# A change to a kernel

A Trainium2 kernel in raw Bass. Each change is traced through the code before it is run; then its result is given, and at the end why.

## The inputs

From the reference program:

~~~python
kernel_name = 'mk_gnn_resnorm_d1_gnn_r8_859a8e'
_drawn_inputs = setup_inputs
def setup_inputs(seed: int=0):
    np.random.seed(seed)
    _w = jnp.asarray
    def _rec_inputs():
        import jax
        import jax.numpy as jnp
        _gk = jax.random.key(seed)
        x = -0.0003713 + 1 * jax.random.normal(jax.random.fold_in(_gk, 1), (12500, 128), jnp.float32)
        src = jax.random.randint(jax.random.fold_in(_gk, 2), (200000,), 0, 12500, jnp.int32)
        dst = jax.random.randint(jax.random.fold_in(_gk, 3), (200000,), 0, 12500, jnp.int32)
        _o = jnp.argsort(dst, stable=True)
        src = src[_o]
        dst = dst[_o]
        edge_type_8 = jax.random.randint(jax.random.fold_in(_gk, 12), (200000,), 0, 8, jnp.int32)
        return (x, src, dst, edge_type_8)
    x, src, dst, edge_type_8 = _rec_inputs()
    def _L0_gnn_setup():
        import jax, jax.numpy as jnp
        import numpy as np
        N_NODES = 12500
        N_EDGES = 200000
        HIDDEN = 128
        N_REL = 8
        N_BASES = 8
        N_LAYERS = 2
        def _rgcn_conv(x, src, dst, et, basis, comp, root, bias):
            W = jnp.einsum('rb,bio->rio', comp, basis)
            xw = jnp.einsum('ni,rio->nro', x, W)
            msgs = xw[src, et]
            seg = dst * N_REL + et
            summed = jax.ops.segment_sum(msgs, seg, num_segments=N_NODES * N_REL)
            cnt = jax.ops.segment_sum(jnp.ones((msgs.shape[0],), x.dtype), seg, num_segments=N_NODES * N_REL)
            mean = summed / jnp.maximum(cnt, 1.0)[:, None]
            agg = mean.reshape(N_NODES, N_REL, HIDDEN).sum(axis=1)
            return agg + x @ root + bias
        key = jax.random.key(seed)
        ks = jax.random.split(key, 8)
        x = jax.random.normal(ks[0], (N_NODES, HIDDEN), dtype=jnp.float32)
        edge_index = jax.random.randint(ks[1], (2, N_EDGES), 0, N_NODES, dtype=jnp.int64)
        edge_type = jax.random.randint(ks[2], (N_EDGES,), 0, N_REL, dtype=jnp.int64)
        s = 1.0 / np.sqrt(HIDDEN)
        basis = jax.random.normal(ks[3], (N_LAYERS, N_BASES, HIDDEN, HIDDEN), dtype=jnp.float32) * s
        comp = jax.random.normal(ks[4], (N_LAYERS, N_REL, N_BASES), dtype=jnp.float32) * (1.0 / np.sqrt(N_BASES))
        root = jax.random.normal(ks[5], (N_LAYERS, HIDDEN, HIDDEN), dtype=jnp.float32) * s
        bias = jnp.zeros((N_LAYERS, HIDDEN), dtype=jnp.float32)
        return {'x': x, 'edge_index': edge_index, 'edge_type': edge_type, 'basis': basis, 'comp': comp, 'root': root, 'bias': bias}
    _L0_gnn_all = _L0_gnn_setup()
    _L0_gnn_in = {k: v for k, v in _L0_gnn_all.items() if k in ('basis', 'comp', 'root', 'bias')}
    del _L0_gnn_all
    return {'x': x, 'src': src, 'dst': dst, 'edge_type_8': edge_type_8, 'L0_gnn_basis': _L0_gnn_in['basis'], 'L0_gnn_comp': _L0_gnn_in['comp'], 'L0_gnn_root': _L0_gnn_in['root'], 'L0_gnn_bias': _L0_gnn_in['bias']}
def setup_inputs(seed=0):
    import zlib
    import numpy as np
    out = dict(_drawn_inputs(seed))
    spreads = {'L0_gnn_bias': (0.0, 0.1)}
    factors = {}
    for name, (base, spread) in spreads.items():
        noise = np.random.default_rng([zlib.crc32(name.encode()), seed]).standard_normal(out[name].shape)
        drawn = base * np.exp(spread * noise) if base else spread * noise
        out[name] = jnp.asarray(drawn.astype(out[name].dtype))
    for name, factor in factors.items():
        out[name] = (out[name] * factor).astype(out[name].dtype)
    return out
~~~

## The kernel

This version passes the check below. Parts that the changes do not touch are left out, as marked.

~~~python
import numpy as np
import concourse.bass as bass
from concourse import mybir
from concourse.alu_op_type import AluOpType as ALU
from contextlib import ExitStack
F32 = mybir.dt.float32
I32 = mybir.dt.int32
BF16 = mybir.dt.bfloat16
ACT = mybir.ActivationFunctionType
P = 128
EPS = 1e-5
COUNT_BITS = 4095
TRUE_BY_SCHEDULE = "the schedule on the chip takes them from counts of tiles and windows, bounded by the shapes"
def build(nc, x, srcT, src_tail, etT, et_tail, dst_ends, dst, et, basis, comp, root, bias, out):
    N, H = x.shape
    E = dst.shape[0]
    LAYERS, RELS, BASES = comp.shape
    R = 128
    TILES = -(-E // R)
    FULL = E // R
    TAIL = E - FULL * R
    assert TAIL
    PACK = 5
    PACK_EDGES = PACK * R
    PACKS = -(-TILES // PACK)
    FULL_PACKS = E // PACK_EDGES
    assert FULL_PACKS == PACKS - 1
    PAD = PACKS * PACK_EDGES - E
    WIN = P
    WINDOWS = -(-N // WIN)
    TURN = 8
    TURNS = -(-(PACKS + WINDOWS - 1) // TURN)
    STEPS = TURNS * TURN
    GROUPS = -(-STEPS // P)
    RING = 100
    HALF = RING // 2
    FLIGHT = 20
    GROUP = 10
    LAG = RING - FLIGHT
    IN_RING = RING // PACK
    assert RING % PACK == 0
    ROUNDS = TILES // RING
    REST = TILES - ROUNDS * RING
    assert REST and ROUNDS >= 4 and HALF % GROUP == 0 and GROUP % PACK == 0
    ROWS = 125
    COLS = E // ROWS
    assert ROWS * COLS == E
    TROWS = -(-PACKS // P)
    TLAST = PACKS - (TROWS - 1) * P
    CH = 512
    CHUNKS = -(-N // CH)
    SPAN = 2
    assert SPAN * P >= P + WINDOWS
    BIG = 100000.0
    assert max(PACKS, STEPS + 1) <= COUNT_BITS
    NODE_TILES = -(-N // P)
    STAGES = 6
    HOTS = 4
    assert TURN % HOTS == 0
    def width(c):
        return min(CH, N - c * CH)
    def parts(c):
        return [(k, min(P, width(c) - k)) for k in range(0, width(c), P)]
    def pieces(c):
        whole = width(c) // P * P
        return [q for q in ((0, P, whole), (whole, width(c) - whole, H)) if q[1] and q[2]]
    keys = nc.dram_tensor("keys", (PACKS, PACK_EDGES), F32).ap()
    counts = nc.dram_tensor("counts", (PACKS, PACK_EDGES), F32).ap()
    products = [nc.dram_tensor(f"products{n}", (N * RELS, H), F32).ap() for n in range(LAYERS)]
    idxT = nc.dram_tensor("idxT", (R, TILES), I32).ap()
    step_pack = nc.dram_tensor("step_pack", (GROUPS * P, 2), I32).ap()
    step_col = nc.dram_tensor("step_col", (GROUPS * P, 1), I32).ap()
    pack_step = nc.dram_tensor("pack_step", (TROWS * P, 1), I32).ap()
    with ExitStack() as ctx:
        def sb(name, shape, dt=F32):
            return ctx.enter_context(nc.sbuf_tensor(name, shape, dt))
        def sem(name):
            return ctx.enter_context(nc.semaphore(name))
        hT = sb("hT", [P, N])
        aggT = sb("aggT", [P, (WINDOWS + 1) * WIN])
        ring = sb("ring", [P, RING * P])
        relnorm = sb("relnorm", [P, 2, PACK, STEPS])
        W = sb("W", [P, LAYERS, RELS * H])
        onehot = sb("onehot", [P, HOTS * PACK, P])
        S = sb("S", [P, 2, 8 * P])
        rows = sb("rows", [P, HOTS * PACK, P])
        misc = rows
        idx_rest = sb("idx_rest", [P, REST], I32)
        iota = misc[:, 0:SPAN, :].rearrange("p k c -> p (k c)")
        seg_order = sb("seg_order", [P, P])
        ident = sb("ident", [P, P])
        ones = misc[:, SPAN, :]
        compB = misc[:, SPAN + 1, 0:LAYERS * RELS * BASES]
        part = sb("part", [P, 1])
        step_no = sb("step_no", [P, GROUPS])
        tile_base = sb("tile_base", [P, TROWS])
        rootW = sb("rootW", [P, LAYERS, H])
        biasT = sb("biasT", [P, LAYERS])
        idx = sb("idx", [P, 2, HALF], I32)
        sched_i = sb("sched_i", [TROWS, P], I32)
        before = sb("before", [TROWS, TROWS])
        carry = sb("carry", [TROWS, 1])
        offT = sb("offT", [P, TROWS])
        one_dd = sb("one_dd", [P, TROWS, 3], BF16)
        dd = sb("dd", [P, TROWS])
        found = sb("found", [P, GROUPS, 3])
        tmpg = sb("tmpg", [P, 3, GROUPS])
        win128 = sb("win128", [P, GROUPS])
        idxg = sb("idxg", [P, GROUPS], I32)
        stile = sb("stile", [P, GROUPS, 2], I32)
        scol = sb("scol", [P, GROUPS], I32)
        first_last = sb("first_last", [P, 4])
        ends = misc[:, SPAN + 2, 0:2 * RELS]
        bounds = misc[:, SPAN + 2, 2 * RELS:6 * RELS]
        init = misc[:, SPAN + 2, 6 * RELS:8 * RELS]
        NB = 8
        stats = W[:, 0, 0:NB * 24].rearrange("p (q i k) -> p q i k", q=NB, k=6)
        moments = W[:, 0, NB * 24:NB * 32].rearrange("p (q i k) -> p q i k", q=NB, k=2)
        rstd = W[:, 0, NB * 32:NB * 44].rearrange("p (q k i) -> p q k i", q=NB, k=3)
        epsc = sb("epsc", [P, 1])
        bank = [ctx.enter_context(nc.psum_tensor(f"bank{i}", [P, 512], F32)) for i in range(8)]
        carry_psum, turned_psum = bank[3][0:TROWS, 256:257], bank[3][:, 264:264 + 2 * TROWS]
        seg_psum = bank[7][:, 0:P]
        a = 0
        def carve(n):
            nonlocal a
            v = aggT[0:ROWS, a:a + n]
            a += n
            return v
        dst_f = carve(COLS + 2)
        et_f = carve(COLS)
        keep = carve(COLS + 1)
        mine = carve(COLS)
        pair_f = aggT[0:ROWS, N - 2 * COLS:N]
        dst_i, et_i = dst_f.bitcast(I32), et_f.bitcast(I32)
        total = dst_f[:, 0:COLS]
        key, count = pair_f[:, 0:COLS], pair_f[:, COLS:2 * COLS]
        tile_nodes = aggT[0:TROWS, a:a + 2 * P].bitcast(I32).rearrange("p (k j) -> p k j", k=2)
        tile_win = aggT[0:TROWS, a + 2 * P:a + 4 * P].rearrange("p (k j) -> p k j", k=2)
        sched = aggT[0:TROWS, a + 4 * P:a + 8 * P].rearrange("p (k j) -> p k j", k=4)
        assert a + 8 * P <= N - 2 * COLS
        spare = relnorm[:, :, :, :].rearrange("p t k s -> p (t k s)")
        stage = ring[:, 0:STAGES * RELS * H].rearrange("p (s c) -> p s c", s=STAGES)
        at = STAGES * RELS * H
        mask = ring[:, at:at + TROWS * SPAN * P // 2].bitcast(BF16).rearrange("p (b s) -> p b s", b=TROWS)
        at += TROWS * SPAN * P // 2
        ones_bf = ring[:, at:at + P // 2].bitcast(BF16)
        at += P // 2
        src_all = ring[:, at:at + TILES].bitcast(I32)
        et_all = ring[:, at + TILES:at + 2 * TILES].bitcast(I32)
        assert at + 2 * TILES <= RING * P
        diag = spare[:, 0:8 * P].rearrange("p (k c) -> p k c", c=P)
        at = 8 * P
        boundT = spare[0:RELS, at:at + 4 * P].rearrange("p (k c) -> p k c", k=4)
        runT = spare[0:RELS, at + 4 * P:at + 8 * P].rearrange("p (k c) -> p k c", k=4)
        assert at + 8 * P <= 2 * PACK * STEPS
        basis_sb = onehot[:, 0:LAYERS * BASES, :].rearrange("p (l b) o -> p l b o", l=LAYERS)
        x_in = S[:, :, :].rearrange("p a (b c) -> p (a b) c", b=2)
        rows_out = x_in
        pair_in = aggT[:, 0:GROUPS * 2 * PACK_EDGES].rearrange("p (b t s) -> p b t s", b=GROUPS, t=2)
        assert GROUPS * 2 * PACK_EDGES <= N - 2 * COLS
        assert 2 * PAD == PACK * P
        pad_row = misc[0:1, SPAN + 3:SPAN + 8, :].rearrange("a k c -> a (k c)").rearrange("a (h c) -> a h c", h=2)
        final_x = onehot[:, 0:16, :].rearrange("p (a b) o -> p a (b o)", a=4)
        iota_done, const_done = sem("iota_done"), sem("const_done")
        cleared = sem("cleared")
        tiles_in, edges_in, weights_in, rest_in = sem("tiles_in"), sem("edges_in"), sem("weights_in"), sem("rest_in")
        comp_in, basis_in = sem("comp_in"), sem("basis_in")
        x_loaded = [sem(f"x_loaded{k}") for k in range(4)]
        x_turned, x_kept = sem("x_turned"), sem("x_kept")
        diag_made, diag_used, w_summed, w_kept = sem("diag_made"), sem("diag_used"), sem("w_summed"), sem("w_kept")
        dve_step = sem("dve_step")
        to_pe, from_pe = sem("sched_to_pe"), sem("sched_from_pe")
        mask_made, mask_used = sem("mask_made"), sem("mask_used")
        sched_ready, tables_out = sem("sched_ready"), sem("tables_out")
        bounds_to_pe, bounds_from_pe, init_kept = sem("bounds_to_pe"), sem("bounds_from_pe"), sem("init_kept")
        pairs_ready, pairs_out = sem("pairs_ready"), sem("pairs_out")
        pair_got = [sem(f"pair_got{k}") for k in range(2)]
        turned_in, idx_made, idx_out = sem("turned_in"), sem("idx_made"), sem("idx_out")
        rel_made, table_turned, table_kept = sem("rel_made"), sem("table_turned"), sem("table_kept")
        v_made, ln_ready, ln_done = sem("v_made"), sem("ln_ready"), sem("ln_done")
        var_ready, std_ready = sem("var_ready"), sem("std_ready")
        x_again = [sem(f"x_again{k}") for k in range(4)]
        out_done = [sem(f"out_done{k}") for k in range(4)]
        class Layer:
            def __init__(self, n):
                self.n = n
                self.got = [sem(f"got{k}_{n}") for k in range(FLIGHT // GROUP)]
                self.idx_in = [sem(f"idx_in{k}_{n}") for k in range(2)]
                self.landed = sem(f"landed_{n}")
                self.multiplied, self.staged = sem(f"multiplied_{n}"), sem(f"staged_{n}")
                self.stored = [sem(f"stored{k}_{n}") for k in range(STAGES)]
                self.root_made = sem(f"root_made_{n}")
                self.agg_ready = sem(f"agg_ready_{n}")
                self.onehots = sem(f"onehots_{n}")
                self.matched = sem(f"matched_{n}")
                self.taken = sem(f"taken_{n}")
                self.scattered = sem(f"scattered_{n}")
                self.added = sem(f"added_{n}")
                self.relu_made = sem(f"relu_made_{n}")
                self.made, self.made_pool = sem(f"made_{n}"), sem(f"made_pool_{n}")
        layers = [Layer(n) for n in range(LAYERS)]
        def move_rows(eng, dram, sbuf, c, to_dram, done):
            whole = width(c) // P * P
            for lo, n, w in ((0, P, whole), (whole, width(c) - whole, width(c) - whole)):
                if w:
                    d = dram[c * CH + lo:c * CH + lo + w, :].rearrange("(t p) f -> p t f", p=n)
                    s = sbuf[0:n, lo:lo + w // n * H].rearrange("p (t f) -> p t f", f=H)
                    eng.dma_start(*((d, s) if to_dram else (s, d))).then_inc(done, 16)
        def store_rows(eng, dram, sbuf, c, done):
            move_rows(eng, dram, sbuf, c, True, done)
        def moves(c):
            return (width(c) >= P) + (width(c) % P > 0)
        def stores(k, upto=CHUNKS):
            return sum(moves(c) for c in range(k, upto, 4))
        def over_turns(eng, body):
            body(0)
            with eng.Fori(1, TURNS) as i:
                body(i)
        def by_pool(L, c):
            return L.n == 1 and c % 2 == 1
        def nodes(c):
            return slice(c * CH, c * CH + width(c))
        def wait_made(eng, L, c):
            pool = sum(by_pool(L, k) for k in range(c + 1))
            if pool:
                eng.wait_ge(L.made_pool, pool)
            eng.wait_ge(L.made, c + 1 - pool)
        def tile_nodes_of(i):
            return slice(i * P, min(N, i * P + P))
        def stored_count(q):
            return len(range(q, NODE_TILES, STAGES))
        def tiles_of(c):
            return range(c * (CH // P), min(NODE_TILES, (c + 1) * (CH // P)))
        def steps_of(g):
            return min(P, STEPS - g * P)
        table_parts = [(g, half, lo, hi) for g in range(GROUPS) for half in range(2) for lo, hi in ((0, 3), (3, PACK))]
        T_BANKS = ((4, 5, 6, 7), (0, 1, 2, 3, 4, 5))
        LEAD = 8
        PER_CHUNK = RELS * BASES // LEAD
        def variance(dve, v, c, link):
# ... lines 242 to 247 left out
            for i, (k, n) in enumerate(parts(c)):
                ins = v.bn_stats(stats[0:n, q, i, :], bank[q][0:n, k:k + H])
            link(ins)
            for i, (k, n) in enumerate(parts(c)):
                ins = v.bn_aggr(moments[0:n, q, i, :], stats[0:n, q, i, :])
            ins.then_inc(var_ready, 1)
        def factors(dve, v, c, link):
            q, m = c % NB, len(parts(c))
            dve.wait_ge(var_ready, c + 1)
            dve.wait_ge(std_ready, c + 1)
            link(v.reciprocal(rstd[:, q, 1, 0:m], rstd[:, q, 0, 0:m]))
            v.scalar_tensor_tensor(rstd[:, q, 2, 0:m], moments[:, q, 0:m, 0], -1.0, rstd[:, q, 1, 0:m],
                                   ALU.mult, ALU.mult).then_inc(ln_ready, 1)
        block = ctx.enter_context(nc.Block())
        @block.gpsimd
        def _(pool):
# ... lines 264 to 279 left out
            pool.wait_ge(pairs_ready, 1)
            for half, (of_packs, of_edges) in enumerate(((keys, key), (counts, count))):
                flat = of_packs.rearrange("t k -> (t k)")
                g.dma_start(flat[0:E].rearrange("(p c) -> p c", p=ROWS), of_edges).then_inc(pairs_out, 16)
                g.dma_start(flat[E:].rearrange("(a c) -> a c", a=1), pad_row[:, half, :]).then_inc(pairs_out, 16)
            pool.wait_ge(pairs_out, 64)
            for k in range(GROUPS):
                if k >= 2:
                    pool.wait_ge(pair_got[k % 2], 32 * (k // 2))
                for half, of_packs in enumerate((keys, counts)):
                    g.indirect_dma_start(out=pair_in[:, k, half], out_offset=None, in_=of_packs,
                                         in_offset=bass.IndirectOffsetOnAxis(ap=idxg[:, k:k + 1], axis=0)
                                         ).then_inc(pair_got[k % 2], 16)
            def gather(L, slot, index):
                g.indirect_dma_start(out=ring[0:R, slot * P:(slot + 1) * P], out_offset=None, in_=products[L.n],
                                     in_offset=bass.IndirectOffsetOnAxis(ap=index, axis=0)
                                     ).then_inc(L.got[slot // GROUP % (FLIGHT // GROUP)], 16)
# ... lines 297 to 321 left out
            L = layers[1]
# ... lines 323 to 333 left out
        def _(sp):
            def load_idx(L, chunk, k):
                sp.dma_start(idx[0:R, k], idxT[:, bass.ds(chunk * HALF, HALF)]).then_inc(L.idx_in[k], 16)
# ... lines 337 to 352 left out
            def ends_at(k, first, rows, cols, to):
                sp.dma_start(to, dst_ends[k, first:first + rows * cols].rearrange("(t j) -> t j", j=cols)).then_inc(tiles_in, 16)
# ... lines 355 to 368 left out
            def store_products(L):
                for i in range(NODE_TILES):
                    w = tile_nodes_of(i)
                    sp.wait_ge(L.staged, 2 * i + 2)
                    sp.dma_start(products[L.n].rearrange("(n r) f -> n (r f)", r=RELS)[w, :],
                                 stage[0:w.stop - w.start, i % STAGES, :]).then_inc(L.stored[i % STAGES], 16)
            def done_by(first, n):
                return nc.values_load_multi_w_load_instructions(
                    pack_step[bass.ds(first + 1, n * (GROUP // PACK)), :].rearrange("(k g) a -> a k g", g=GROUP // PACK)[
                        :, :, GROUP // PACK - 1], engines=[mybir.EngineType.SP], min_val=1, max_val=STEPS + 1,
                    skip_runtime_bounds_check_because=TRUE_BY_SCHEDULE)[1]
            def pass_on(L, block, landings, n, done):
                if done is not None:
                    sp.wait_ge(L.taken, done & COUNT_BITS)
                    sp.nop(nofuse=True)
                sp.wait_ge(L.got[block % 2], landings * (16 * GROUP) - 16 * (GROUP - n))
                sp.sem_inc(L.landed, -(-n // PACK))
            def turn(L, t, reload=(True, True), first=False):
                per_half, per_turn = HALF // GROUP, RING // GROUP
# ... lines 388 to 419 left out
        def _(act):
            s = nc.scalar
            act.dma_start(compB[:], comp.rearrange("l r b -> (l r b)").rearrange("(a n) -> a n", a=1)
                          .to_broadcast([P, LAYERS * RELS * BASES])).then_inc(comp_in, 16)
            for c in range(4):
                move_rows(act, x, x_in[:, c], c, False, x_loaded[c])
            def scale_diag(n):
                if n == 0:
                    act.wait_ge(comp_in, 16)
                    act.wait_ge(const_done, 1)
                if n >= 8:
                    act.wait_ge(diag_used, n - 7)
                s.activation(diag[:, n % 8], ident[:], ACT.Copy, scale=compB[:, n:n + 1]).then_inc(diag_made, 1)
            def keep_w(q):
                act.wait_ge(w_summed, q + 1)
                s.activation(W[:, q // 2, q % 2 * 512:(q % 2 + 1) * 512], bank[4 + q % 2][:], ACT.Copy).then_inc(w_kept, 1)
            def keep_x(c):
                act.wait_ge(x_turned, c + 1)
                s.activation(hT[:, c * CH:c * CH + width(c)], bank[c % 2][:, 0:width(c)], ACT.Copy).then_inc(x_kept, 1)
                if c + 4 < CHUNKS:
                    move_rows(act, x, x_in[:, c % 4], c + 4, False, x_loaded[c % 4])
            def keep_product(L, i):
                n = tile_nodes_of(i).stop - i * P
                if i >= STAGES:
                    act.wait_ge(L.stored[i % STAGES], 16 * (i // STAGES))
                for half in range(2):
                    j = 2 * i + half
                    act.wait_ge(L.multiplied, j + 1)
                    s.activation(stage[0:n, i % STAGES, half * 512:(half + 1) * 512],
                                 bank[T_BANKS[L.n][j % len(T_BANKS[L.n])]][0:n, :], ACT.Copy).then_inc(L.staged, 1)
            def start_agg(L, c):
                act.wait_ge(L.root_made, c + 1)
                s.activation(aggT[:, c * CH:c * CH + width(c)], bank[c % 2][:, 0:width(c)], ACT.Identity,
                             bias=biasT[:, L.n:L.n + 1]).then_inc(L.agg_ready, 1)
            for c in range(LEAD):
# ... lines 455 to 470 left out
            for q, (g, half, lo, hi) in enumerate(table_parts):
                act.wait_ge(table_turned, q + 1)
                m = steps_of(g)
                s.activation(relnorm[0:R, half, lo:hi, g * P:g * P + m],
                             bank[6 + q % 2][0:R, 0:(hi - lo) * P].rearrange("p (k s) -> p k s", s=P)[:, :, 0:m],
                             ACT.Copy).then_inc(table_kept, 1)
            for c in range(CHUNKS):
                start_agg(layers[0], c)
            def take(L, i):
                _, v = nc.values_load_multi_w_load_instructions(
                    step_pack[bass.ds(i * TURN, TURN), :].rearrange("(a s) c -> a (s c)", a=1),
                    engines=[mybir.EngineType.Activation], min_val=0, max_val=(RING - PACK) * P,
                    skip_runtime_bounds_check_because=TRUE_BY_SCHEDULE)
                for u in range(TURN):
                    if u % 2 == 0:
                        act.wait_ge(L.landed, v[2 * (u + 1)] & COUNT_BITS)
                        act.nop(nofuse=True)
                        if not isinstance(i, int) or u >= HOTS:
                            act.wait_ge(L.scattered, i * TURN + u + 3 - HOTS)
                    s.activation(rows[0:R, u % HOTS * PACK:(u % HOTS + 1) * PACK, :].rearrange("p k c -> p (k c)"),
                                 ring[0:R, bass.ds(v[2 * u + 1], PACK * P)], ACT.Copy).then_inc(L.taken, 1)
            for L in layers:
                if L.n == 0:
                    act.wait_ge(tables_out, 48)
                else:
                    for i in range(NODE_TILES):
                        keep_product(L, i)
                    for c in range(CHUNKS):
# ... lines 499 to 503 left out
            def deviation(c):
                q, m = c % NB, len(parts(c))
                act.wait_ge(var_ready, c + 1)
                s.activation(rstd[:, q, 0, 0:m], moments[:, q, 0:m, 1], ACT.Sqrt, bias=epsc[:]).then_inc(std_ready, 1)
                if c + 4 < CHUNKS:
                    move_rows(act, x, final_x[:, c % 4], c + 4, False, x_again[c % 4])
            def normalise(c):
                q, o = c % NB, c % 4
                act.wait_ge(ln_ready, c + 1)
                if c >= 4:
                    act.wait_ge(out_done[o], 16 * stores(o, c))
                for i, (k, n) in enumerate(parts(c)):
                    last = s.activation(rows_out[0:n, o, k:k + H], bank[q][0:n, k:k + H], ACT.Identity,
                                        bias=rstd[0:n, q, 2, i:i + 1], scale=rstd[0:n, q, 1, i:i + 1])
                last.then_inc(ln_done, 1)
# ... lines 519 to 524 left out
        def _(pe):
            t = nc.tensor
            pe.wait_ge(const_done, 1)
            def turn_x(c):
                pe.wait_ge(x_loaded[c % 4], 16 * stores(c % 4, c + 1))
                if c >= 2:
                    pe.wait_ge(x_kept, c - 1)
                for k, n in parts(c):
                    last = t.transpose(bank[c % 2][:, k:k + n], x_in[0:n, c % 4, k:k + H], ident[0:n, 0:n])
                last.then_inc(x_turned, 1)
            def w_product(n):
# ... lines 536 to 540 left out
                if n % 32 == 0 and q >= 2:
                    pe.wait_ge(w_kept, q - 1)
                t.matmul(bank[4 + q % 2][:, r % 4 * H:(r % 4 + 1) * H], diag[:, n % 8], basis_sb[:, l, b, :],
                         start=(b == 0), stop=(b == BASES - 1)).then_inc(diag_used, 1)
                if n % 32 == 31:
                    pe.wait_ge(diag_used, n + 1)
                    pe.sem_inc(w_summed, 1)
            def multiply(L, i):
                w, banks = tile_nodes_of(i), T_BANKS[L.n]
                for half in range(2):
                    j = 2 * i + half
                    if j >= len(banks):
                        pe.wait_ge(L.staged, j - len(banks) + 1)
                    t.matmul(bank[banks[j % len(banks)]][0:w.stop - w.start, :], hT[:, w],
                             W[:, L.n, half * 512:(half + 1) * 512], start=True, stop=True).then_inc(L.multiplied, 1)
            def root_product(L, c):
                if c >= 2:
                    pe.wait_ge(L.agg_ready, c - 1)
                t.matmul(bank[c % 2][:, 0:width(c)], rootW[:, L.n, :], hT[:, c * CH:c * CH + width(c)],
                         start=True, stop=True).then_inc(L.root_made, 1)
            def turn_bounds():
                pe.wait_ge(bounds_to_pe, 1)
                for k in range(4):
                    last = t.transpose(bank[2][0:RELS, k * P:k * P + ROWS], bounds[0:ROWS, k * RELS:(k + 1) * RELS],
                                       ident[0:ROWS, 0:ROWS])
                last.then_inc(bounds_from_pe, 1)
            def sum_carry():
                pe.wait_ge(to_pe, 1)
                t.matmul(carry_psum, before[:], sched[:, 1, P - 1:P], start=True, stop=True).then_inc(from_pe, 1)
            def turn_runs():
                pe.wait_ge(bounds_to_pe, 2)
                for k in range(2):
                    last = t.transpose(bank[2][0:ROWS, k * RELS:(k + 1) * RELS], runT[:, k, 0:ROWS], ident[0:RELS, 0:RELS])
                last.then_inc(bounds_from_pe, 1)
            def turn_schedule():
                pe.wait_ge(to_pe, 2)
                t.transpose(turned_psum[:, 0:TROWS], sched[:, 2, :], ident[0:TROWS, 0:TROWS])
                t.transpose(turned_psum[:, TROWS:2 * TROWS], sched[:, 0, :], ident[0:TROWS, 0:TROWS]).then_inc(from_pe, 1)
            def count_masks():
                pe.wait_ge(mask_made, TROWS)
                for k in range(GROUPS):
                    for i in range(min(k + 1, TROWS)):
                        m = mask[:, i, (k - i) * P:(k - i + 1) * P] if k - i < SPAN else ones_bf
                        last = t.matmul(bank[3][:, 3 * k:3 * k + 3], m, one_dd[:, i, :], start=(i == 0),
                                        stop=(i == min(k, TROWS - 1)))
                last.then_inc(mask_used, 1)
            def multiply_first(c):
                for i in tiles_of(c):
                    multiply(layers[0], i)
                    if i == 9:
                        turn_bounds()
                    elif i == 11:
                        sum_carry()
                    elif i == 13:
                        turn_runs()
                    elif i == 15:
                        turn_schedule()
                    elif i == 19:
                        count_masks()
            turn_x(0)
            for c in range(LEAD):
                turn_x(c + 1)
                for n in range(c * PER_CHUNK, (c + 1) * PER_CHUNK):
                    w_product(n)
            pe.wait_ge(w_kept, 2)
            for c in range(LEAD, CHUNKS):
                if c > LEAD:
                    turn_x(c)
                pe.wait_ge(x_kept, c - LEAD + 1)
                multiply_first(c - LEAD)
            pe.wait_ge(x_kept, CHUNKS)
            for c in range(CHUNKS - LEAD, CHUNKS):
                multiply_first(c)
            L = layers[0]
            pe.wait_ge(L.staged, 2 * NODE_TILES)
            for n in range(RELS * BASES, LAYERS * RELS * BASES):
                w_product(n)
            for q, (g, half, lo, hi) in enumerate(table_parts):
                pe.wait_ge(rel_made, g + 1)
                if q >= 2:
                    pe.wait_ge(table_kept, q - 1)
                for k in range(lo, hi):
                    last = t.transpose(bank[6 + q % 2][0:R, (k - lo) * P:(k - lo + 1) * P],
                                       pair_in[:, g, half, k * R:(k + 1) * R], ident[:])
                last.then_inc(table_turned, 1)
            for c in range(CHUNKS):
                root_product(L, c)
            def scatter(L, i):
                for u in range(TURN):
                    pe.wait_ge(L.onehots, i * TURN + u + 1)
                    pe.wait_ge(L.taken, i * TURN + u + 1)
                    for k in range(PACK):
                        at = u % HOTS * PACK + k
                        last = t.matmul(bank[u % HOTS][:, 0:P], rows[0:R, at, :], onehot[0:R, at, :],
                                        start=(k == 0), stop=(k == PACK - 1))
                    last.then_inc(L.scattered, 1)
            for L in layers:
                if L.n == 1:
                    for i in range(NODE_TILES):
                        if i % (CH // P) == 0:
                            wait_made(pe, layers[0], i // (CH // P))
                        multiply(L, i)
                    pe.wait_ge(L.staged, 2 * NODE_TILES)
                    for c in range(CHUNKS):
                        root_product(L, c)
                pe.wait_ge(L.agg_ready, CHUNKS)
                over_turns(pe, lambda i: scatter(L, i))
            for c in range(CHUNKS):
                wait_made(pe, layers[1], c)
                pe.wait_ge(x_again[c % 4], 16 * stores(c % 4, c + 1))
                if c >= NB:
                    pe.wait_ge(ln_done, c - NB + 1)
                for k, n in parts(c):
                    t.matmul(bank[c % NB][0:n, k:k + H], hT[:, c * CH + k:c * CH + k + n], ident[:], start=True, stop=False)
                    last = t.matmul(bank[c % NB][0:n, k:k + H], ident[0:n, 0:n], final_x[0:n, c % 4, k:k + H],
                                    start=False, stop=True)
                last.then_inc(v_made, 1)
        @block.vector
        def _(dve):
            v = nc.vector
            chain = [0]
            def link(ins):
                chain[0] += 1
                ins.then_inc(dve_step, 1)
                dve.wait_ge(dve_step, chain[0])
            v.memset(src_all[:, FULL:TILES], 0)
            link(v.memset(et_all[:, FULL:TILES], 0))
            dve.sem_inc(cleared, 1)
            v.memset(tile_nodes, 0)
            v.memset(dst_i[:, 0:1], N + 1)
            link(v.memset(dst_i[:, COLS + 1:COLS + 2], N + 1))
            dve.sem_inc(cleared, 1)
            v.memset(pad_row[:, 0, :], -1.0)
            v.memset(pad_row[:, 1, :], 0.0)
            v.memset(epsc[:], EPS)
            v.memset(aggT[:, N:], 0.0)
            v.memset(runT, 0.0)
            dve.wait_ge(iota_done, 1)
            v.tensor_scalar(ident[:], iota[:, 0:P], part[:], None, ALU.is_equal)
            link(v.tensor_scalar(before[:], iota[0:TROWS, 0:TROWS], part[0:TROWS], None, ALU.is_gt))
            dve.sem_inc(const_done, 1)
            dve.wait_ge(turned_in, 64)
            link(v.scalar_tensor_tensor(src_all, src_all, float(RELS), et_all, ALU.mult, ALU.add))
            dve.sem_inc(idx_made, 1)
            dve.wait_ge(edges_in, 64)
            v.tensor_tensor(keep, dst_i[:, 1:COLS + 2], dst_i[:, 0:COLS + 1], ALU.is_equal)
            v.tensor_scalar(first_last[0:ROWS, 0:1], dst_i[:, 1:2], float(RELS), None, ALU.mult)
            v.tensor_scalar(first_last[0:ROWS, 1:2], dst_i[:, COLS:COLS + 1], float(RELS), None, ALU.mult)
            link(v.scalar_tensor_tensor(key, dst_i[:, 1:COLS + 1], float(RELS), et_i, ALU.mult, ALU.add))
            v.tensor_scalar(ends[0:ROWS, 0:RELS], iota[0:ROWS, 0:RELS], first_last[0:ROWS, 0:1], None, ALU.add)
            link(v.tensor_scalar(ends[0:ROWS, RELS:], iota[0:ROWS, 0:RELS], first_last[0:ROWS, 1:2], None, ALU.add))
            for r in range(2 * RELS):
                link(v.tensor_scalar(mine, key, ends[0:ROWS, r:r + 1], 0.0, ALU.is_equal, ALU.add,
                                     accum_out=bounds[0:ROWS, r:r + 1]))
            link(v.tensor_tensor(first_last[0:ROWS, 2:3], first_last[0:ROWS, 0:1], first_last[0:ROWS, 1:2], ALU.is_equal))
            v.tensor_scalar(bounds[0:ROWS, 2 * RELS:3 * RELS], ones[0:ROWS, 0:RELS], first_last[0:ROWS, 2:3], keep[:, 0:1],
                            ALU.mult, ALU.mult)
            link(v.tensor_scalar(bounds[0:ROWS, 3 * RELS:], ones[0:ROWS, 0:RELS], first_last[0:ROWS, 2:3],
                                 keep[:, COLS:COLS + 1], ALU.mult, ALU.mult))
            dve.sem_inc(bounds_to_pe, 1)
            link(v.tensor_copy(key, dst_i[:, 1:COLS + 1]))
            dve.wait_ge(tiles_in, 6 * 16)
            link(v.tensor_scalar(tile_nodes, tile_nodes, WIN.bit_length() - 1, None, ALU.logical_shift_right))
            link(v.tensor_copy(tile_win, tile_nodes))
            link(v.memset(tile_win[0:1, 1, 0:1], -1.0))
            link(v.scalar_tensor_tensor(sched[:, 0, :], tile_win[:, 0, :], -1.0, tile_win[:, 1, :], ALU.add, ALU.subtract))
            link(v.tensor_tensor_scan(sched[:, 1, :], ones[0:TROWS, :], sched[:, 0, :], 0.0, ALU.mult, ALU.add))
            dve.sem_inc(to_pe, 1)
            dve.wait_ge(bounds_from_pe, 1)
            link(v.tensor_copy(boundT[:, :, 0:ROWS], bank[2][0:RELS, :].rearrange("p (k c) -> p k c", k=4)[:, :, 0:ROWS]))
            v.tensor_tensor_scan(runT[:, 2, 0:ROWS], boundT[:, 2, 0:ROWS], boundT[:, 1, 0:ROWS], 0.0, ALU.mult, ALU.add)
            link(v.tensor_tensor_scan(runT[:, 3, 0:ROWS][:, ::-1], boundT[:, 3, 0:ROWS][:, ::-1],
                                      boundT[:, 0, 0:ROWS][:, ::-1], 0.0, ALU.mult, ALU.add))
            v.tensor_copy(runT[:, 0, 1:ROWS], runT[:, 2, 0:ROWS - 1])
            link(v.tensor_tensor(runT[:, 1, 0:ROWS - 1], runT[:, 2, 0:ROWS - 1], runT[:, 3, 1:ROWS], ALU.add))
            dve.sem_inc(bounds_to_pe, 1)
            dve.wait_ge(from_pe, 1)
            link(v.tensor_copy(carry[:], carry_psum))
            link(v.tensor_scalar(sched[:, 3, :], sched[:, 1, :], carry[:], None, ALU.add))
            link(v.tensor_tensor(sched[:, 2, :], tile_win[:, 0, :], sched[:, 3, :], ALU.subtract))
            link(v.tensor_copy(sched_i[:], sched[:, 2, :]))
            dve.sem_inc(to_pe, 1)
            dve.wait_ge(bounds_from_pe, 2)
            link(v.tensor_copy(init[0:ROWS, :], bank[2][0:ROWS, 0:2 * RELS]))
            dve.wait_ge(from_pe, 2)
            v.tensor_scalar(tmpg[:, 0, 0:1], part[:], float(TLAST), BIG, ALU.is_ge, ALU.mult)
            v.memset(one_dd[:, :, 0], 1.0)
            v.tensor_copy(ones_bf, ones[:])
            v.tensor_copy(dd[:], turned_psum[:, TROWS:2 * TROWS])
            link(v.tensor_copy(one_dd[:, :, 1], turned_psum[:, TROWS:2 * TROWS]))
            v.tensor_tensor(one_dd[:, :, 2], dd[:], one_dd[:, :, 1], ALU.subtract)
            link(v.tensor_tensor(offT[:], turned_psum[:, 0:TROWS], tile_base[:], ALU.subtract))
            link(v.tensor_tensor(offT[:, TROWS - 1:TROWS], offT[:, TROWS - 1:TROWS], tmpg[:, 0, 0:1], ALU.add))
            for i in range(TROWS):
                w = min(SPAN, GROUPS - i) * P
                v.tensor_scalar(mask[:, i, 0:w], iota[:, 0:w], offT[:, i:i + 1], None, ALU.is_ge).then_inc(mask_made, 1)
            def count_pairs(r):
                link(v.tensor_scalar(mine, et_i, float(r), None, ALU.is_equal))
                link(v.tensor_tensor_scan(total, keep[:, 0:COLS], mine, init[0:ROWS, r:r + 1], ALU.mult, ALU.add))
                link(v.tensor_tensor_scan(total[:, ::-1], keep[:, 1:COLS + 1][:, ::-1], total[:, ::-1],
                                          init[0:ROWS, RELS + r:RELS + r + 1], ALU.mult, ALU.max))
                link(v.copy_predicated(count, mine.bitcast(mybir.dt.uint32), total))
            count_pairs(0)
            dve.wait_ge(mask_used, 1)
            link(v.tensor_copy(found[:], bank[3][:, 0:3 * GROUPS].rearrange("p (g c) -> p g c", c=3)))
            tile1 = found[:, :, 0]
            link(v.tensor_tensor(tmpg[:, 2, :], found[:, :, 1], found[:, :, 2], ALU.add))
            link(v.tensor_tensor(tmpg[:, 0, :], tmpg[:, 2, :], step_no[:], ALU.add))
            v.tensor_scalar(win128[:], tmpg[:, 0, :], float(P), None, ALU.mult)
            v.tensor_scalar(scol[:], tmpg[:, 0, :], float(WINDOWS), float(WIN), ALU.min, ALU.mult)
            v.tensor_scalar(idxg[:], tile1, -1.0, None, ALU.add)
            v.tensor_copy(stile[:, :, 0], tile1)
            link(v.tensor_scalar(tmpg[:, 1, :], tile1, -1.0, None, ALU.add))
            for k in range(1, PACKS // IN_RING + 1):
                link(v.tensor_scalar(tmpg[:, 2, :], tile1, float(k * IN_RING + 1), float(IN_RING), ALU.is_ge, ALU.mult))
                link(v.tensor_tensor(tmpg[:, 1, :], tmpg[:, 1, :], tmpg[:, 2, :], ALU.subtract))
            link(v.tensor_scalar(stile[:, :, 1], tmpg[:, 1, :], float(PACK * P), None, ALU.mult))
            dve.sem_inc(sched_ready, 1)
            for r in range(1, RELS):
                count_pairs(r)
            dve.sem_inc(pairs_ready, 1)
            for k in range(GROUPS):
                dve.wait_ge(pair_got[k % 2], 32 * (k // 2 + 1))
                v.tensor_scalar(pair_in[:, k, 0], pair_in[:, k, 0], win128[:, k:k + 1], None, ALU.subtract)
                link(v.tensor_scalar(pair_in[:, k, 1], pair_in[:, k, 1], 1.0, None, ALU.max))
                v.reciprocal(pair_in[:, k, 1], pair_in[:, k, 1]).then_inc(rel_made, 1)
            dve.wait_ge(table_kept, len(table_parts))
            dve.wait_ge(tables_out, 48)
            dve.wait_ge(w_kept, 2 * LAYERS)
            link(v.tensor_copy(seg_psum, seg_order[:]))
            for L in layers:
                dve.sem_inc(L.scattered, 1)
                dve.sem_inc(L.added, 2)
            def match(L, i, u):
                hot = onehot[0:R, u % HOTS * PACK:(u % HOTS + 1) * PACK, :]
                of_turn = relnorm[0:R, :, :, bass.ds(i * TURN, TURN)]
                keys = of_turn[:, 0, :, u:u + 1].to_broadcast([R, PACK, P])
                weights = of_turn[:, 1, :, u:u + 1].to_broadcast([R, PACK, P])
                v.tensor_tensor(hot, seg_psum[0:R].unsqueeze(1).to_broadcast([R, PACK, P]), keys,
                                ALU.is_equal).then_inc(L.matched, 1)
                dve.wait_ge(L.matched, i * TURN + u + 1)
                v.tensor_tensor(hot, hot, weights, ALU.mult).then_inc(L.onehots, 1)
            def add_step(L, at, u, col):
                dve.wait_ge(L.scattered, at + 1)
                dve.wait_ge(L.added, at + 1)
                to = aggT[:, bass.ds(col, WIN)]
                v.tensor_tensor(to, to, bank[u % HOTS][:, 0:P], ALU.add).then_inc(L.added, 1)
            def columns(first, n):
                _, cols = nc.values_load_multi_w_load_instructions(
                    step_col[bass.ds(first, n), :].rearrange("s a -> a s"), engines=[mybir.EngineType.DVE],
                    min_val=0, max_val=WINDOWS * WIN, skip_runtime_bounds_check_because=TRUE_BY_SCHEDULE)
                return cols
            for L in layers:
                def body(i):
                    first = isinstance(i, int) and i == 0
                    if first:
                        match(L, i, 0)
                        dve.wait_ge(L.agg_ready, CHUNKS)
                        cols = columns(0, TURN - 1)
                    else:
                        cols = columns(i * TURN - 1, TURN)
                    for u in range(first, TURN):
                        match(L, i, u)
                        add_step(L, i * TURN + u, (u - 1) % HOTS, cols[u - first])
                over_turns(dve, body)
                add_step(L, STEPS, (TURN - 1) % HOTS, columns(STEPS - 1, 1)[0])
                dve.wait_ge(L.added, STEPS + 2)
                for c in range(CHUNKS + 4):
                    if c < CHUNKS and not by_pool(L, c):
                        w = nodes(c)
                        v.scalar_tensor_tensor(hT[:, w], aggT[:, w], 0.0, hT[:, w], ALU.max, ALU.add).then_inc(L.made, 1)
                    if L.n == 1 and 2 <= c < CHUNKS + 2:
                        variance(dve, v, c - 2, link)
                    if L.n == 1 and c >= 4:
                        factors(dve, v, c - 4, link)
def kernel(x, src, dst, edge_type_8, L0_gnn_basis, L0_gnn_comp, L0_gnn_root, L0_gnn_bias):
    import concourse.bacc as bacc
    from concourse.bass_utils import run_bass_kernel_spmd
    src, dst, et = np.asarray(src), np.asarray(dst), np.asarray(edge_type_8)
    rows = 128
    full = src.shape[0] // rows * rows
    pack = 5 * rows
    packed = dst.shape[0] // pack * pack
    arrays = {
        "x": np.asarray(x),
        "srcT": np.ascontiguousarray(src[:full].reshape(-1, rows).T),
        "src_tail": np.ascontiguousarray(src[full:]),
        "etT": np.ascontiguousarray(et[:full].reshape(-1, rows).T),
        "et_tail": np.ascontiguousarray(et[full:]),
        "dst_ends": np.ascontiguousarray(dst[:packed].reshape(-1, pack)[:, [0, -1]].T),
        "dst": dst, "et": et,
        "basis": np.asarray(L0_gnn_basis), "comp": np.asarray(L0_gnn_comp),
        "root": np.asarray(L0_gnn_root), "bias": np.asarray(L0_gnn_bias),
    }
    arrays = {k: np.ascontiguousarray(a) for k, a in arrays.items()}
    nc = bacc.Bacc("TRN2", target_bir_lowering=False, num_devices=1)
    args = [nc.dram_tensor(k, a.shape, mybir.dt.from_np(a.dtype), kind="ExternalInput").ap() for k, a in arrays.items()]
    out = nc.dram_tensor("out", arrays["x"].shape, F32, kind="ExternalOutput").ap()
    build(nc, *args, out)
    r = run_bass_kernel_spmd(nc, [arrays], core_ids=[0])
    return r.results[0]["out"]
~~~

## The check

Each version is built for the chip and then run in the instruction-level simulator with its race detector on. The run must end, and the outputs must be finite and agree with the reference within bounds. A version can fail by a data race, a semaphore race, a deadlock, NaN or inf, wrong values, a read of memory that it has not written, or a refusal by the build. The simulator fills memory that was never written with NaN and refuses most reads of bytes that still belong to an earlier tile.

## Change 1, to the kernel above

~~~diff
--- before.py
+++ after.py
@@ -118,7 +118,11 @@
         moments = W[:, 0, NB * 24:NB * 32].rearrange("p (q i k) -> p q i k", q=NB, k=2)
         rstd = W[:, 0, NB * 32:NB * 44].rearrange("p (q k i) -> p q k i", q=NB, k=3)
         epsc = sb("epsc", [P, 1])
-        bank = [ctx.enter_context(nc.psum_tensor(f"bank{i}", [P, 512], F32)) for i in range(8)]
+        bank = [ctx.enter_context(nc.psum_tensor(f"bank{i}", [P, 512], F32)) for i in range(4)]
+        wide = ctx.enter_context(nc.psum_tensor("wide", [P, 2, 512], F32))
+        bank += [wide[:, k, :] for k in range(2)]
+        bank += [ctx.enter_context(nc.psum_tensor(f"bank{i}", [P, 512], F32)) for i in range(6, 8)]
+        hot_psum = wide[:, :, :].rearrange("p b c -> p (b c)")[:, 0:PACK * P].rearrange("p (k c) -> p k c", k=PACK)
         carry_psum, turned_psum = bank[3][0:TROWS, 256:257], bank[3][:, 264:264 + 2 * TROWS]
         seg_psum = bank[7][:, 0:P]
         a = 0
@@ -627,7 +631,7 @@
                 root_product(L, c)
             def scatter(L, i):
                 for u in range(TURN):
-                    pe.wait_ge(L.onehots, i * TURN + u + 1)
+                    pe.wait_ge(L.onehots, i * TURN + u + 2)
                     pe.wait_ge(L.taken, i * TURN + u + 1)
                     for k in range(PACK):
                         at = u % HOTS * PACK + k
@@ -771,15 +775,17 @@
             for L in layers:
                 dve.sem_inc(L.scattered, 1)
                 dve.sem_inc(L.added, 2)
+                dve.sem_inc(L.onehots, 1)
             def match(L, i, u):
                 hot = onehot[0:R, u % HOTS * PACK:(u % HOTS + 1) * PACK, :]
                 of_turn = relnorm[0:R, :, :, bass.ds(i * TURN, TURN)]
                 keys = of_turn[:, 0, :, u:u + 1].to_broadcast([R, PACK, P])
                 weights = of_turn[:, 1, :, u:u + 1].to_broadcast([R, PACK, P])
-                v.tensor_tensor(hot, seg_psum[0:R].unsqueeze(1).to_broadcast([R, PACK, P]), keys,
+                dve.wait_ge(L.onehots, i * TURN + u + 1)
+                v.tensor_tensor(hot_psum, seg_psum[0:R].unsqueeze(1).to_broadcast([R, PACK, P]), keys,
                                 ALU.is_equal).then_inc(L.matched, 1)
                 dve.wait_ge(L.matched, i * TURN + u + 1)
-                v.tensor_tensor(hot, hot, weights, ALU.mult).then_inc(L.onehots, 1)
+                v.tensor_tensor(hot, hot_psum, weights, ALU.mult).then_inc(L.onehots, 1)
             def add_step(L, at, u, col):
                 dve.wait_ge(L.scattered, at + 1)
                 dve.wait_ge(L.added, at + 1)
~~~

### Trace

**Step 1. The diff, hunk by hunk.**
- PSUM allocation: `bank` becomes four single banks, then `wide` of [P, 2, 512] F32, whose halves are `bank[4]` and `bank[5]`, then banks 6 and 7. `hot_psum` is a [P, 5, 128] view of the first 640 columns of `wide`.
- `scatter` on PE: the wait on `L.onehots` rises from `i * TURN + u + 1` to `+ 2`.
- DVE prelude: `dve.sem_inc(L.onehots, 1)` for each layer.
- `match` on DVE: new wait `L.onehots >= i * TURN + u + 1`. The compare now writes `hot_psum`, and the multiply reads `hot_psum` and writes the SBUF `hot`.

**Step 2. Space and shape.** One row of `wide` is 2 * 512 * 4 = 4096 bytes, two banks. The total is 4 + 2 + 2 = 8 banks, exactly the 8 of PSUM. `hot_psum` covers 640 * 4 = 2560 bytes: all of `bank[4]` and columns 0 to 127 of `bank[5]`. The list order keeps indices 0 to 7. `bank[4]` and `bank[5]` are now APs rather than tensors. They are sliced as `[:]` or with two ranges, and `ones[:]` already slices an AP that way. Shape and space close.

**Step 3. Operands of the two instructions.** The compare reads `seg_psum` (bank 7) and `keys` (SBUF); the multiply reads `hot_psum` and `weights` (SBUF). The Trainium skill's PSUM page allows a VectorE instruction one tensor input from PSUM, and each has one. The output to PSUM is F32, a 4-byte dtype. The skill says that one instruction may read several PSUM banks. Nothing printed forbids a VectorE write over two banks, and no finding rests on it.

**Step 4. Do the `onehots` counts agree?** The prelude gives 1. At step 0 the match waits for 1 and passes; its multiply raises the count to 2; PE waits for 0 + 2. At step 9 (i = 1, u = 1) the match waits for 10, which is the prelude plus multiplies 0 to 8, and PE waits for 11, which needs multiply 9. At the last step, STEPS - 1, PE waits for STEPS + 1, the final total. All increments come from DVE, and each multiply follows a wait for the one before, so no other increment can stand in. `hot_psum` is a single buffer, and the new wait keeps compare n + 1 from overwriting it before multiply n has finished. The read of `hot_psum` follows `dve.wait_ge(L.matched, i * TURN + u + 1)`. The semaphores close.

**Step 5. Is the SBUF `hot` slot free when the multiply writes it?** Slot u % 4 was last read by the scatter four steps earlier. Before match n, `add_step(n - 1)` waits for `scattered >= n`. With the prelude's 1, that means scatters 0 to n - 2 are done, which covers n - 4. Closed.

**Step 6. Who else uses banks 4 and 5 before layer 0's matches?** `T_BANKS[0]` is (4, 5, 6, 7), and `keep_w` reads `bank[4 + q % 2]`. The W products of layer 1, n = 64 to 127, come on PE after `pe.wait_ge(L.staged, 2 * NODE_TILES)`, so ACT's reads of layer 0's products are over before them. 128 products in groups of 32 make 4 increments of `w_kept`, and DVE runs `dve.wait_ge(w_kept, 2 * LAYERS)`, which is 4. Part of `w_product` is left out, but the counts at its end are printed. During layer 0's matches the table transposes (banks 6 and 7) are over by `table_kept`, root products use banks 0 and 1, and scatters use 0 to 3. Layer 0 closes.

**Step 7. Who uses banks 4 and 5 around layer 1's matches?** `T_BANKS[1]` is (0, 1, 2, 3, 4, 5). PE's `multiply(layers[1], i)` writes `bank[banks[j % 6]]` for j = 0 to 195, so j = 4, 5, 10, 11, up to 190, 191 land in banks 4 and 5. ACT's `keep_product` reads each of them. Those six banks leave out 7, where `seg_psum` lives.

What holds match (layer 1, step 0) back? In `body(0)` the order is `match(L, i, 0)` first, then `dve.wait_ge(L.agg_ready, CHUNKS)`. Only later matches stand behind `agg_ready`. In the kernel before the change this early match read bank 7 and wrote SBUF, so banks 0 to 5 were not involved.

Now its only new wait is `L.onehots >= 1`, on layer 1's own semaphore, and the prelude met that before layer 0 began. On DVE the match comes straight after layer 0's 25 instructions for `hT`, each incrementing `made`.

**Step 8. Can PE already be past those banks through some other wait?** PE needs `made` of layer 0 to start each chunk, which orders PE after DVE's `hT` writes and not the reverse. Nothing makes DVE wait for `multiplied` or `staged` of layer 1. `dve.wait_ge(L.added, STEPS + 2)` concerns layer 0 alone.

Timing points the same way. By the formulas of the Trainium skill's VectorE page, an ACT copy of 512 PSUM columns costs about (172 + 512) / 1.2 = 570 ns. The 196 copies take about 112 us, and PE may run only six products ahead of them. DVE's 25 `hT` instructions of 512 columns take roughly 0.7 us each, under 20 us together. When DVE issues this compare, most products are still to be written in banks 4 and 5.

So DVE's write and read of `hot_psum` run among PE's writes and ACT's reads of the same bytes, with no semaphore between them. The PSUM page says that two engines on one bank and quadrant at once raise a collision, and that the hardware does not arbitrate. Values may also go wrong: a product overwritten by a 0/1 mask before ACT copies it, or a mask overwritten before the multiply. The missing order exists on every schedule.

**Step 9. The rest of layer 1.** Matches from step 1 on stand behind `agg_ready` at 25, which follows PE's `L.staged` wait for 196, so they are clear of the products. The final matmuls into banks 0 to 7 wait for `made` of layer 1, after DVE's last match. Part of `variance` is left out; it runs after the matches too. No second fault appears.

**Step 10. Weighing.** The counts, operands and space hold. The one fault is layer 1's first `match`, issued ahead of `agg_ready`, writing banks 4 and 5 while layer 1's products pass through them. With the race detector on, the forecast is a report of unordered PSUM access between DVE and PE or ACT, ahead of any comparison of values.

Verdict before the run: it fails with a data race (chance of passing: 4 in 100).

### Result

The version failed with a data race.

~~~text
PsumBankConflict: PSUM bank conflict (core 0): DVE WRITE(wide) and the earlier PE WRITE(wide) both use PSUM bank 4, partitions 0-31, and nothing orders them: the earlier instruction is PE instruction #2596 and engine DVE is only synchronized with PE instructions through #2585.
Prior Instruction I-6189 :  PE Matmult wait:S[staged_1]>=5 out=[dt.float32@wide_set:[[1024, 128], [1, 512]]] in=[dt.float32@W_set+1024:[[2048, 128], [1, 512]], dt.float32@hT_set+640:[[12500, 128], [1, 128]]] start_tensor_calc=True stop_tensor_calc=True tile_size=(128, 128) tile_position=(0, 0)  update:S[multiplied_1]++1
Current Instruction I-7707 : DVE TensorTensor wait:S[onehots_1]>=1 out=[dt.float32@wide_set:[[1024, 128], [1, 640]]] in=[dt.float32@bank7_set:[[512, 128], [0, 5], [1, 128]], dt.float32@relnorm_set:[[4160, 128], [416, 5], [0, 128]]] op=AluOpType.is_equal  update:S[matched_1]++1
~~~

## Trying a fix

Steps 7 and 8 found this. The PE line is layer 1's product j = 10: `staged_1>=5`, `hT_set+640`, bank 4. The DVE line, `onehots_1>=1`, is layer 1's first compare into `wide`. It must follow `agg_ready`, whose 25 counts follow all 196 `staged` copies.

~~~diff
--- before.py
+++ after.py
@@ -801,6 +801,6 @@
                     first = isinstance(i, int) and i == 0
                     if first:
+                        dve.wait_ge(L.agg_ready, CHUNKS)
                         match(L, i, 0)
-                        dve.wait_ge(L.agg_ready, CHUNKS)
                         cols = columns(0, TURN - 1)
                     else:
~~~

PE starts root products only after `staged` reaches 196, so `agg_ready` at 25 orders the compare after every PE write and ACT read of banks 4 and 5. No printed step leading to `agg_ready` needs a match, in either layer, so no deadlock follows. Counts and space stay unchanged. The remaining risk is a later fault hidden by this one, in the loop's use of `wide` or in left-out lines. Chance of passing: 92 in 100.

The patched version passed the check.

The patched version passed the check and was not run on a chip. It clears the reported conflict but adds more order than needed. "It must follow `agg_ready`" is too strong: waiting on layer 1's `staged` at 196 suffices. The first match's overlap with root products and `start_agg` is given up in both layers. "No printed step leading to `agg_ready` needs a match, in either layer" is false as written: layer 1's `agg_ready` needs layer 0's matches, but these come before the new wait in DVE's order, so it adds no cycle. The line of layer 1 that makes `agg_ready` on ACT is among the left-out lines; the printed PE wait for `CHUNKS` shows that the count must reach 25.

## Why change 1 failed

The deciding rule, in the message and the Trainium skill's PSUM page, is that two engines must be ordered on one bank and quadrant. Before the change, the early match wrote only SBUF and read bank 7, outside `T_BANKS[1]`, so it needed no order against the products.

A chip could go wrong too: the page reports unarbitrated collisions and wrong data, and the mask and the product also share bytes.

The trace in hindsight. Steps 7 and 8 decided it, and they hold. The recount agrees: 98 node tiles give 196 products, and those in bank 4 run j = 4, 10, up to 190.

Step 3's VectorE write over two banks passes the build and simulator, since the patched version keeps it. Step 6 leaned in part on `w_product`, partly left out, and step 9 on `variance`; the printed waits carried both conclusions. Step 8's durations are estimates, and the missing order does not depend on them. The passing run showed no second fault.

To carry over. When a scratch buffer moves from SBUF into PSUM banks that another phase cycles through, check the first use in every layer: an instruction hoisted ahead of the phase's wait may have been safe only because it touched none of those banks.
